# A change to a kernel

A Trainium2 kernel in raw Bass for eight cores. Each change is traced through the code before it is run; then its result is given, and at the end why.

## The inputs

From the reference program:

~~~python
kernel_name = 'mk_xattn_seq_d4_seqx_r4_e0c585'
~~~

The reference program's inputs, by name, type and shape, before any split over the cores:

~~~text
x: float32 [8, 256, 256]
ctx_1024: float32 [8, 256, 256]
mask_Bx1x1xS2_if1: int32 [8, 1, 1, 256]
mask_Bx1xSxS2_if1: int32 [8, 1, 256, 256]
L0_xattn_sa_wq: float32 [256, 256]
L0_xattn_sa_bq: float32 [256]
L0_xattn_sa_wk: float32 [256, 256]
L0_xattn_sa_bk: float32 [256]
L0_xattn_sa_wv: float32 [256, 256]
L0_xattn_sa_bv: float32 [256]
L0_xattn_sa_wo: float32 [256, 256]
L0_xattn_sa_bo: float32 [256]
L0_xattn_ca_wq: float32 [256, 256]
L0_xattn_ca_bq: float32 [256]
L0_xattn_ca_wk: float32 [256, 256]
L0_xattn_ca_bk: float32 [256]
L0_xattn_ca_wv: float32 [256, 256]
L0_xattn_ca_bv: float32 [256]
L0_xattn_ca_wo: float32 [256, 256]
L0_xattn_ca_bo: float32 [256]
L0_xattn_ffn_w1: float32 [1024, 256]
L0_xattn_ffn_b1: float32 [1024]
L0_xattn_ffn_w2: float32 [256, 1024]
L0_xattn_ffn_b2: float32 [256]
L0_xattn_ln1_g: float32 [256]
L0_xattn_ln1_b: float32 [256]
L0_xattn_ln2_g: float32 [256]
L0_xattn_ln2_b: float32 [256]
L0_xattn_ln3_g: float32 [256]
L0_xattn_ln3_b: float32 [256]
L1_xattn_e_wq: float32 [256, 256]
L1_xattn_e_wk: float32 [256, 256]
L1_xattn_e_wv: float32 [256, 256]
L1_xattn_e_wm: float32 [256, 256]
L1_xattn_e_w1: float32 [256, 512]
L1_xattn_e_w2: float32 [512, 256]
L1_xattn_e_g1: float32 [256]
L1_xattn_e_b1: float32 [256]
L1_xattn_e_g2: float32 [256]
L1_xattn_e_b2: float32 [256]
L1_xattn_d_wq0: float32 [256, 256]
L1_xattn_d_wk0: float32 [256, 256]
L1_xattn_d_wv0: float32 [256, 256]
L1_xattn_d_wm0: float32 [256, 256]
L1_xattn_d_wq1: float32 [256, 256]
L1_xattn_d_wk1: float32 [256, 256]
L1_xattn_d_wv1: float32 [256, 256]
L1_xattn_d_wm1: float32 [256, 256]
L1_xattn_d_w1: float32 [256, 512]
L1_xattn_d_w2: float32 [512, 256]
L1_xattn_d_g0: float32 [256]
L1_xattn_d_b0: float32 [256]
L1_xattn_d_g1: float32 [256]
L1_xattn_d_b1: float32 [256]
L1_xattn_d_g2: float32 [256]
L1_xattn_d_b2: float32 [256]
L2_xattn_sa_ln_g: float32 [256]
L2_xattn_sa_ln_b: float32 [256]
L2_xattn_sa_in_w: float32 [768, 256]
L2_xattn_sa_in_b: float32 [768]
L2_xattn_sa_out_w: float32 [256, 256]
L2_xattn_sa_out_b: float32 [256]
L2_xattn_ca_q_ln_g: float32 [256]
L2_xattn_ca_q_ln_b: float32 [256]
L2_xattn_ca_kv_ln_g: float32 [256]
L2_xattn_ca_kv_ln_b: float32 [256]
L2_xattn_ca_in_w: float32 [768, 256]
L2_xattn_ca_in_b: float32 [768]
L2_xattn_ca_out_w: float32 [256, 256]
L2_xattn_ca_out_b: float32 [256]
L2_xattn_moe_ln_g: float32 [256]
L2_xattn_moe_ln_b: float32 [256]
L2_xattn_router_w: float32 [8, 256]
L2_xattn_router_b: float32 [8]
L2_xattn_e_fc1_w: float32 [8, 1024, 256]
L2_xattn_e_fc1_b: float32 [8, 1024]
L2_xattn_e_fc2_w: float32 [8, 256, 1024]
L2_xattn_e_fc2_b: float32 [8, 256]
L3_xattn_mmha_wq: float32 [256, 256]
L3_xattn_mmha_wq_b: float32 [256]
L3_xattn_mmha_wk: float32 [256, 256]
L3_xattn_mmha_wk_b: float32 [256]
L3_xattn_mmha_wv: float32 [256, 256]
L3_xattn_mmha_wv_b: float32 [256]
L3_xattn_mmha_wo: float32 [256, 256]
L3_xattn_mmha_wo_b: float32 [256]
L3_xattn_mha_wq: float32 [256, 256]
L3_xattn_mha_wq_b: float32 [256]
L3_xattn_mha_wk: float32 [256, 256]
L3_xattn_mha_wk_b: float32 [256]
L3_xattn_mha_wv: float32 [256, 256]
L3_xattn_mha_wv_b: float32 [256]
L3_xattn_mha_wo: float32 [256, 256]
L3_xattn_mha_wo_b: float32 [256]
L3_xattn_ln1_g: float32 [256]
L3_xattn_ln1_b: float32 [256]
L3_xattn_ln2_g: float32 [256]
L3_xattn_ln2_b: float32 [256]
L3_xattn_ln3_g: float32 [256]
L3_xattn_ln3_b: float32 [256]
L3_xattn_ffn_w1: float32 [256, 1024]
L3_xattn_ffn_b1: float32 [1024]
L3_xattn_ffn_w2: float32 [1024, 256]
L3_xattn_ffn_b2: float32 [256]
~~~

## The kernel

This version passes the check below. Parts that the changes do not touch are left out, as marked.

~~~python
from contextlib import ExitStack
import numpy as np
import concourse.bass as bass
from concourse import mybir
F32 = mybir.dt.float32
F32R = mybir.dt.float32r
BF16 = mybir.dt.bfloat16
I32 = mybir.dt.int32
U32 = mybir.dt.uint32
ALU = mybir.AluOpType
ACT = mybir.ActivationFunctionType
AX = mybir.AxisListType
P = 128
B = 8
S = 256
D = 256
NT = S // P
NF = D // P
H = 16
DH = D // H
G = P // (2 * DH)
NE = 8
FE = 1024
# ... lines 24 to 28 left out
HALF = 64
FIRST, SECOND, GUARD, MASK_ROW, THIRD = 0, DH, 2 * DH, 2 * DH + 2, 3 * DH
# ... lines 31 to 34 left out
LB = P + P // LD
UNIT = 4 * NF * D
# ... lines 37 to 43 stand in the diff
ROWS = {"L0s": ["L0_xattn_sa_bv", "L0_xattn_sa_bo", "L0_xattn_ln1_g", "L0_xattn_ln1_b"],
        "L0c": ["L0_xattn_ca_bv", "L0_xattn_ca_bo", "L0_xattn_ln2_g", "L0_xattn_ln2_b"],
# ... lines 46 to 67 left out
for _n, _k in [(n, NF) for n in COLS] + [("L0_xattn_ffn_b1", 8), ("L3_xattn_ffn_b1", 8),
                                         ("experts", NE * FE // P), ("router_w", NF * NE), ("router_b", NE),
                                         ("iota", NE), ("key_ones", 1), ("query_ones", 1), ("even", 1), ("odd", 1), ("heads", 2 * 2 * G), ("ident", P),
                                         ("blocks", LB)]:
    COFF[_n] = _o
# ... lines 73 to 89 stand in the diff
    "L1c": dict(front=11, turned=3, queries=6, message=6, product=1),
    "L1df": dict(front=12, turned=3),
# ... lines 92 to 95 left out
def piece(x):
    return slice(x * PIECE, (x + 1) * PIECE)
class Mark:
    def __init__(self, sem, base):
        self.sem, self.base = sem, base
    def at(self, k):
        return self.sem, self.base + k
class Core:
    def __init__(self, nc, ctx, d):
        self.nc, self.ctx, self.d = nc, ctx, d
        sb = lambda n, s, t=F32: ctx.enter_context(nc.sbuf_tensor(n, s, t))
# ... lines 107 to 123 left out
        self.hi = [sb(f"w_hi{i}", [P, UNIT], F32R) for i in range(HI_SLOTS)]
        self.rows = [sb(f"rows{i}", [P, MAXROWS, D]) for i in range(ROW_SLOTS)]
        self.cols = sb("cols", [P, NCOLS])
        self.sel = sb("sel", [P, 4, G, P], F32R)
        self.ident = self.cols[:, COFF["ident"]:COFF["ident"] + P]
        self.ident_heads = self.ident.rearrange("p (g i x) -> p g i x", g=G, i=2)
        self.ident_bf = sb("ident_bf", [P, P], BF16)
        self.still = self.ident_bf[:, :].unsqueeze(1).broadcast_to([P, 2 * S // P, P])
        self.eps = sb("eps", [P, 1])
# ... lines 133 to 142 stand in the diff
        self.qh = sb("qh", [P, NF, S], F32R)
        self.ql = sb("ql", [P, NF, S], F32R)
        self.kh = sb("kh", [P, NF, S], F32R)
        self.kl = sb("kl", [P, NF, S], F32R)
        self.xh, self.xl = self.qh, self.ql
# ... lines 148 to 154 stand in the diff
        self.rcp_sums = sb("rcp_sums", [P, NF, NT, 2 * G])
        self.on = sb("on", [P, NF, S])
# ... lines 157 to 170 left out
        self.psum = ctx.enter_context(nc.psum_tensor("psum", [P, 8, 512], F32))
        self.unit_in = [self.mark(f"unit_in{i}", 0) for i in range(RING)]
        self.unit_done = {}
    def mark(self, name, k):
        if name not in self.sems:
            self.sems[name] = self.ctx.enter_context(self.nc.semaphore(name))
            self.counts[name] = 0
        m = Mark(self.sems[name], self.counts[name])
        self.counts[name] += k
        return m
    def keep_warm(self, pe, n, bank):
# ... lines 182 to 193 stand in the diff
        return self.psum[:, i, 0:S]
    def col(self, name, j=0):
        c = COFF[name] + j
        return self.cols[:, c:c + 1]
    def unit(self, name):
        return self.ring[UINDEX[name] % RING]
    def unit_ready(self, name):
        i = UINDEX[name]
        return self.unit_in[i % RING].sem, 16 * (i // RING + 1)
# ... lines 203 to 207 left out
class Turn:
    BANKS = 0, 2
    def __init__(self, c, src, ready, out, ln=None, by_tile=True, takes=1):
        self.c, self.src, self.ready, self.out, self.ln = c, src, ready, out, ln
        self.behind = [NT - 1 - t if by_tile else 0 for t in range(NT)]
        self.turned = c.mark("turned", NF)
        self.taken_a = c.mark("turn_taken_act", takes)
        self.taken_v = c.mark("turn_taken_dve", takes)
    def tensor(self, pe):
        c = self.c
        ready, last = self.ready
# ... lines 219 to 246 left out
    def __init__(self, c, src, ready, ln=None):
        super().__init__(c, src, ready, c.xT, ln, takes=1 if ln else 0)
        self.hi_a, self.hi_v = c.mark("turn_hi_act", 1 if ln else NF), c.mark("turn_hi_dve", 1 if ln else 0)
        self.lo = c.mark("turn_lo", NF)
# ... lines 251 to 301 left out
        self.c, self.src, self.from_ = c, src, ready
        self.r = Rstd(c)
        self.normed = c.mark("normed", NT)
        self.ready = self.normed.at(NT)
# ... lines 306 to 321 left out
class Finish:
    def __init__(self, c, kind, layer, state, state_ready, bias, g):
        self.c, self.kind, self.layer, self.state, self.from_, self.bias, self.g = c, kind, layer, state, state_ready, bias, g
# ... lines 325 to 327 left out
        self.ready = self.x_done.at(NT)
# ... lines 329 to 341 left out
    def vector(self, v):
# ... lines 343 to 350 left out
        src = out
        if self.kind == "post":
            src = [c.y[:, t, :] for t in range(NT)]
# ... lines 354 to 366 left out
        for t in range(NT):
            last = c.row(self.layer, self.g + 1) if self.kind == "post" else c.xb[:, t, :]
# ... lines 369 to 384 left out
class Attention:
    Q_BANK, K_BANK = (3, 0), (4, 5)
    SEL_K, SEL_Q = ((6, 7), (4, 5)), ((2, 3), (6, 7))
    ROW_BANKS, GUARD_BANK, COLUMN_BANK, PV_BANK = (0, 1, 2), 3, 4, 6
    LAST_BANK = 1
    BLOCKS = 2 * NF
    HALVES = 2
    UNITS = HALVES * NT
    def __init__(self, c, name, state_ready, bq, bk, kind, g, mask=None, ln=None, kvT=None, kv_ready=None, by_tile=True):
        self.c, self.name, self.bq, self.bk, self.mask = c, name, bq, bk, mask
        self.cross = kvT is not None
# ... lines 396 to 398 left out
        self.kvT, self.kv_ready = kvT if self.cross else c.xT, kv_ready
        n = self.BLOCKS
# ... lines 401 to 409 stand in the diff
        self.neg_rows, self.guards = mk("neg_rows", n), mk("guards", n)
# ... lines 411 to 418 stand in the diff
        self.ready = self.fin.ready
        c.unit_done[name] = self.fin.out_psum.at(NT)
        self.fill = None
# ... lines 422 to 427 stand in the diff
    def step(self, engine):
        if self.fill:
# ... lines 430 to 433 left out
    def q_proj(self, pe, f):
        project_features(self.c, pe, self.c.half(self.Q_BANK[f]), self.c.unit(self.name), 0, D, f, self.c.xT
                         ).then_inc(self.q_psum.sem, 1)
# ... lines 437 to 458 stand in the diff
        if mask is not None:
            part = mask[:, tile, :] if self.mask == "self" else mask[:, :]
            at = slice(0, S) if self.mask == "self" else slice(tile * P, (tile + 1) * P)
            m = pe.matmul(out[:, :, at], self.c.ident_bf[:, :], part.unsqueeze(1).broadcast_to([P, 2, at.stop - at.start]),
                          start=False, stop=True, skip_group_check=True)
# ... lines 464 to 470 stand in the diff
            pe.wait_ge(*self.maxed.at(n - rows + 1))
        elif n == 0:
# ... lines 473 to 493 stand in the diff
            for t in range(NT):
# ... lines 495 to 522 stand in the diff
            pe.wait_ge(*self.vx.at(2))
        if self.fill and b == self.BLOCKS // 2 and k == 0:
            pe.wait_ge(*self.fill_left)
        pe.wait_ge(*self.exps.at(self.UNITS * b + 2 * (k + 1)))
        for g in range(G):
            q = self.queries_of(k)
            m = pe.matmul(self.pv_psum(b, 2 * DH * g)[:, q], c.vx[:, k, f * G + g, i, :],
                          c.e[b % 2][:, k, g, q], start=k == 0, stop=k == NT - 1, tile_position=(0, 2 * DH * g),
                          skip_group_check=True)
        if k == NT - 1:
# ... lines 533 to 550 stand in the diff
        for t in range(NT):
            m = pe.matmul(self.sums_at(f)[:, t, i::2], c.pv_sb[:, f, i, t * P:(t + 1) * P], c.cols[:, a + i:a + 2 * G:2],
                          start=True, stop=True)
        if i:
            m.then_inc(self.sums_psum.sem, 1)
    def product(self, pe, f):
# ... lines 557 to 559 left out
        for t in range(NT):
            a = 3 * NF * D + f * D
            m = pe.matmul(c.half(2 * t), c.on[:, f, t * P:(t + 1) * P], w[:, a:a + D], start=f == 0, stop=f == NF - 1,
                          skip_group_check=True)
# ... lines 564 to 578 left out
    def tensor(self, pe):
# ... lines 580 to 599 left out
        c.keep_warm(pe, WARM[self.name]["split"], 2)
        if not self.cross:
# ... lines 602 to 625 stand in the diff
        c.keep_warm(pe, WARM[self.name]["rows2"], 5)
        self.score_rows(pe, 1, 1, 0)
        pe.wait_ge(*self.qx_a.at(NF))
# ... lines 629 to 633 left out
            self.step("tensor")
# ... lines 635 to 642 stand in the diff
            if b == 0 and not self.cross:
# ... lines 644 to 668 left out
                self.step("tensor")
# ... lines 670 to 685 stand in the diff
            self.next.context_keys(pe, 0)
# ... lines 687 to 691 left out
    def k_split(self, a, f):
        c = self.c
        a.wait_ge(*self.k_psum.at(f + 1))
        a.activation(c.kh[:, f, :], c.half(self.K_BANK[f]), ACT.Identity, bias=c.col(self.bk, f)).then_inc(self.k_hi.sem, 1)
    def q_split(self, a, f):
# ... lines 697 to 711 stand in the diff
            i = a.activation(c.qx[:, f, 0:n, :], self.stack_psum(self.SEL_Q[f][0], n), ACT.Copy)
        i.then_inc(self.qx_a.sem, 1)
    def stack_psum(self, bank, n):
        return self.c.psum[:, bank:bank + n // 2, :].rearrange("p a (g s) -> p (a g) s", s=S)
    def mine(self, f, all_tiles):
        return G if f or all_tiles else G // 2
    def scalar(self, a):
# ... lines 719 to 721 left out
        if self.norm:
# ... lines 723 to 740 stand in the diff
        for b in range(self.BLOCKS):
            if b >= 2:
                a.wait_ge(*self.pv.at(b - 1))
            for k in range(NT):
                for j in range(self.HALVES):
                    a.wait_ge(*self.keyed.at(self.UNITS * b + self.HALVES * k + j + 1))
                    bias = dict(bias=c.key_bias[:, k:k + 1]) if self.mask == "keys" else {}
# ... lines 748 to 755 left out
        if self.next:
# ... lines 757 to 765 stand in the diff
        a.activation(c.pv_sb[:, 1, 1, :], self.pv_psum(self.BLOCKS - 1), ACT.Copy).then_inc(self.weighted.sem, 1)
    def k_rest(self, v, f):
        c = self.c
        v.wait_ge(*self.k_hi.at(f + 1))
        v.scalar_tensor_tensor(c.kl[:, f, :], c.half(self.K_BANK[f]), c.col(self.bk, f), c.kh[:, f, :].bitcast(F32),
                               ALU.add, ALU.subtract).then_inc(self.k_lo.sem, 1)
    def q_rest(self, v, f):
        c = self.c
        v.wait_ge(*self.q_hi.at(f + 1))
        v.scalar_tensor_tensor(c.ql[:, f, :], c.half(self.Q_BANK[f]), c.col(self.bq, f), c.qh[:, f, :].bitcast(F32),
                               ALU.add, ALU.subtract).then_inc(self.q_lo.sem, 1)
    def spread_values(self, v):
# ... lines 778 to 780 left out
        src = c.bank(self.V_BANK).rearrange("p t (u x d) -> p t u x d", x=2, d=DH)
        bv = c.row(self.name, 0).rearrange("p (u x d) -> p u x d", x=2, d=DH)
        for x in range(2):
# ... lines 784 to 821 stand in the diff
        v.wait_ge(*self.sums_psum.at(f + 1))
        v.reciprocal(c.rcp_sums[:, f, :, :], self.sums_at(f)).then_inc(self.rcp.sem, 1)
        v.wait_ge(*self.rcp.at(f + 1))
        v.tensor_copy(c.rcp[:, f, :].rearrange("p (t h d) -> p t h d", t=NT, d=DH),
                      c.rcp_sums[:, f, :, :].unsqueeze(3).broadcast_to([P, NT, 2 * G, DH])).then_inc(self.rcp_spread.sem, 1)
# ... lines 827 to 841 stand in the diff
        self.multiply(v, 1)
    def vector(self, v):
# ... lines 844 to 849 left out
            self.norm.apply(v)
# ... lines 851 to 856 stand in the diff
                self.k_rest(v, f)
# ... lines 858 to 878 left out
        for _ in range(2):
# ... lines 880 to 899 left out
class FeedForward:
# ... lines 901 to 907 stand in the diff
        self.beside = None
        self.after = None
# ... lines 910 to 915 left out
        self.hi, self.lo = c.mark("hidden_hi", self.n), c.mark("hidden_lo", self.n)
        self.full_a, self.full_v = c.mark("hidden_act", self.n // 2), c.mark("hidden_dve", self.n // 2)
        self.fin = Finish(c, kind, name, state, state_ready, bias, g)
        self.ready = self.fin.ready
# ... lines 920 to 924 left out
    def split_ahead(self, pool, m):
        c = self.c
        w = c.unit(self.units[m])
        hi, lo = self.weights(m)
# ... lines 929 to 940 left out
    def tensor(self, pe):
# ... lines 942 to 950 left out
        for j in range(n):
# ... lines 952 to 954 left out
            columns = [slice(k * self.hidden + j * P, k * self.hidden + (j + 1) * P) for k in range(NF)]
# ... lines 956 to 1032 left out
        self.cross = context is not None
        mk = c.mark
# ... lines 1035 to 1045 left out
        self.ready = self.fin.ready
# ... lines 1047 to 1197 left out
        self.turned, self.taken = c.mark("normed_context_turned", 1), c.mark("normed_context_taken", NF)
        self.ready = self.taken.at(NF)
# ... lines 1200 to 1215 left out
class ContextLayers:
# ... lines 1217 to 1220 left out
        mk = lambda name, k: c.mark("context_" + name, k)
        self.psum, self.taken = mk("psum", self.STEPS), mk("taken", self.STEPS)
# ... lines 1223 to 1226 left out
        self.xb, self.scaled, self.done = mk("plus_bias", 2), mk("scaled", 2 * NT), mk("done", 2 * NT)
        self.ready = self.done.at(2 * NT)
        self.bank = c.bank(self.BANK)
# ... lines 1230 to 1354 left out
        for _ in range(4):
            yield
        v.wait_ge(*self.psum.at(5))
        psum = self.bank.rearrange("p a n -> p (a n)")[:, 0:NF * LB].rearrange("p (f n) -> p f n", f=NF)
# ... lines 1359 to 1395 left out
    def end(self, v, i):
# ... lines 1397 to 1410 left out
        for i, (out, mark) in enumerate(((self.kt, self.keys), (self.qT, self.queries))):
# ... lines 1412 to 1427 left out
class Experts:
    NB = FE // P // 2
    BANKS = (3, 4, 5, 1)
# ... lines 1431 to 1433 left out
    def __init__(self, c, state_ready, ln):
# ... lines 1435 to 1437 left out
        mk = c.mark
# ... lines 1439 to 1442 left out
        n = NE * self.NB
        self.hid_psum, self.gelu = mk("expert_hidden_psum", n), mk("gelu", 2 * n)
# ... lines 1445 to 1450 stand in the diff
        self.plan = {}
        counts = {}
        for e in range(NE):
            c.unit_done[f"E{e}1"], c.unit_done[f"E{e}2"] = self.hid_psum.at(self.NB * (e + 1)), self.out.at(e + 1)
            for m in range(2):
                ahead = e < self.AHEAD
                hi, lo = ("pool", "pool") if ahead else ("act", ("dve", "pool")[m])
# ... lines 1458 to 1468 left out
    def make_hi(self, eng, copy, e, m):
        c = self.c
        who, n, _, _ = self.plan[e, m]
        w, lo, hi = self.unit(e, m)
# ... lines 1473 to 1475 left out
    def make_lo(self, eng, e, m, at=slice(0, UNIT)):
        who_hi, n_hi, who, n = self.plan[e, m]
        w, lo, hi = self.unit(e, m)
# ... lines 1479 to 1481 left out
    def split_ahead(self, pool, e, m):
        who_hi, n_hi, who_lo, n_lo = self.plan[e, m]
        w, lo, hi = self.unit(e, m)
# ... lines 1485 to 1500 left out
        _, wl, wh = self.unit(e, 0)
# ... lines 1502 to 1513 left out
        _, wl, wh = self.unit(e, 1)
# ... lines 1515 to 1650 left out
    def gpsimd(self, pool):
        for e in range(self.AHEAD, NE):
            for m in range(2):
# ... lines 1654 to 1659 stand in the diff
    with ExitStack() as ctx:
        c = Core(nc, ctx, d)
        sb = lambda n, s, t=F32: ctx.enter_context(nc.sbuf_tensor(n, s, t))
# ... lines 1663 to 1687 left out
        set_up, mask_set, causal_set = c.mark("constants_set", 3), c.mark("masks_set", 5), c.mark("causal_set", 2)
# ... lines 1689 to 1695 stand in the diff
            if i >= RING:
                sp.wait_ge(*c.unit_done[UNITS[i - RING]])
            sp.dma_start(c.ring[i % RING][:, :], d["weights"][i]).then_inc(c.unit_in[i % RING].sem, 16)
        def load_rows(sp, i):
            name = RLAYERS[i]
            if i >= ROW_SLOTS:
                sp.wait_ge(*layers[RLAYERS[i - ROW_SLOTS]].ready)
            n = len(ROWS[name])
            sem = c.mark(f"rows_in{i % ROW_SLOTS}", 0).sem
            sp.dma_start(c.rows[i % ROW_SLOTS][:, 0:n, :],
                         d["rows"][ROFF[name]:ROFF[name] + n, :].partition_broadcast(P)).then_inc(sem, 16)
        class Start:
            def sync(self, sp):
                sp.dma_start(c.X[:, :, :], d["x"]).then_inc(x_in.sem, 16)
                half = UNIT // 2
                sp.dma_start(c.ring[0][:, 0:half], d["weights"][0][:, 0:half]).then_inc(first_in.sem, 16)
# ... lines 1712 to 1716 left out
            def scalar(self, a):
# ... lines 1718 to 1723 left out
                for which, row in KEY_PLACES:
                    a.activation(c.place(which, row), c.ident_heads, ACT.Copy).then_inc(sel_set[1].sem, 1)
# ... lines 1726 to 1732 left out
            def vector(self, v):
# ... lines 1734 to 1737 left out
                v.tensor_copy(c.ident_bf[:, :], c.ident).then_inc(set_up.sem, 1)
                v.wait_ge(*sel_zero.at(1))
                for which, row in QUERY_PLACES:
# ... lines 1741 to 1746 stand in the diff
                for vo in (c.vo, c.vo_ctx):
                    pool.memset(vo[:, :, :, P:LB], 1.0).then_inc(zeros.sem, 1)
# ... lines 1749 to 1751 left out
            def set_masks(self, v):
                v.wait_ge(*mask_in.at(64))
                for out, src in ((c.mask_q, mi[0]), (c.mask_k, mi[1])):
                    v.tensor_scalar(out[:, :, :], src[:, :, :], 0.0, MASKED, ALU.is_equal, ALU.mult).then_inc(mask_set.sem, 1)
                v.tensor_scalar(c.key_bias[:, :], kc, 0.0, MASKED * SCALE, ALU.is_equal, ALU.mult).then_inc(mask_set.sem, 1)
                v.tensor_scalar(c.key_row[:, 0:S], kr[:, 0:S], 0.0, None, ALU.is_equal).then_inc(mask_set.sem, 1)
                v.tensor_scalar(c.key_row[:, S:S + P], kr[:, S:S + P], 0.0, MASKED, ALU.is_equal, ALU.mult).then_inc(mask_set.sem, 1)
# ... lines 1759 to 1764 left out
            def take_context(self, a):
                a.wait_ge(*ctx_turned.at(1))
                a.activation(c.ctxT[:, :, :], c.bank(1), ACT.Copy).then_inc(ctx_taken.sem, 1)
            def double_context(self, pool):
                pool.wait_ge(*ctx_in.at(16))
                pool.tensor_tensor(c.C[:, :, :], c.ctx_in[:, :, :], c.ctx_in[:, :, :], ALU.add).then_inc(doubled.sem, 1)
                pool.wait_ge(*causal_in.at(32))
                for out, src in ((c.causal_q, causal[0]), (c.causal_k, causal[1])):
                    pool.tensor_copy(out[:, :], src).then_inc(causal_set.sem, 1)
# ... lines 1774 to 1776 left out
        def add(stage):
            stages.append(stage)
            return stage
        l0s = add(Attention(c, "L0s", x_in.at(16), "L0_xattn_sa_bq", "L0_xattn_sa_bk", "post", 2, mask="self", by_tile=False))
        ctxn = ContextNorm(c, ctx_taken.at(1))
        l0c = add(Attention(c, "L0c", l0s.ready, "L0_xattn_ca_bq", "L0_xattn_ca_bk", "post", 2, mask="keys",
                            kvT=c.ctxT, kv_ready=ctx_taken.at(1)))
# ... lines 1784 to 1790 stand in the diff
        l0s.fill_left, l0c.fill_left = context.taken.at(7), context.taken.at(context.STEPS - 1)
# ... lines 1792 to 1805 left out
        moe = add(Experts(c, l2c.ready, ln("L2_xattn_moe_ln")))
        l3s = add(Attention(c, "L3s", moe.ready, "L3_xattn_mmha_wq_b", "L3_xattn_mmha_wk_b", "pre", 0, mask="causal",
                            ln=ln("L3_xattn_ln1")))
# ... lines 1809 to 1814 stand in the diff
        l0s.ahead = [(l0f, 0), (l0f, 1)]
        l2s.ahead = [(moe, 0, 0), (moe, 0, 1)]
        l2c.ahead = [(moe, 1, 0), (moe, 1, 1)]
        l3s.ahead = [(l3f, 0), (l3f, 1)]
# ... lines 1819 to 1821 left out
        with nc.Block() as block:
            @block.sync
            def _(sp):
# ... lines 1825 to 1845 left out
            def _(pe):
# ... lines 1847 to 1852 left out
            def _(a):
# ... lines 1854 to 1857 left out
            def _(v):
# ... lines 1859 to 1862 left out
            def _(pool):
# ... lines 1864 to 1905 left out
    half = lambda rows: np.isin(np.arange(P) % HALF, rows).astype(np.float32).reshape(P, 1)
# ... lines 1907 to 1911 left out
    odd = (np.arange(P) // DH % 2).astype(np.float32).reshape(P, 1)
# ... lines 1913 to 1926 left out
        mask, keys = a["mask_Bx1xSxS2_if1"][b, 0], a["mask_Bx1x1xS2_if1"][b, 0, 0]
# ... lines 1928 to 1939 left out
~~~

## The check

Each version is built for the chip and then run in the instruction-level simulator with its race detector on. The run must end, and the outputs must be finite and agree with the reference within bounds. A version can fail by a data race, a semaphore race, a deadlock, NaN or inf, wrong values, a read of memory that it has not written, or a refusal by the build. The simulator fills memory that was never written with NaN and refuses most reads of bytes that still belong to an earlier tile.

## Change 1, to the kernel above

~~~diff
--- before.py
+++ after.py
@@ -37,7 +37,7 @@
 UNITS = ["L0s", "L0c", "L0f1", "L0f2", "L1e", "L1ef", "L1s", "L1c", "L1df", "L2s", "L2c"] + \
         [f"E{e}{m}" for e in range(NE) for m in "12"] + ["L3s", "L3c", "L3f1", "L3f2"]
 UINDEX = {n: i for i, n in enumerate(UNITS)}
-RING = 7
+RING = 6
 HI_SLOTS = 4
 PIECES = 8
 PIECE = UNIT // PIECES
@@ -73,17 +73,17 @@
     _o += _k
 NCOLS = _o
 WARM = {
-    "L0s": dict(front=0, turned=14, split=1, evac=6, guards=4, rows2=1, rows3=0, loop_start=0, columns=0, block=0, loop=0, end=3,
+    "L0s": dict(front=0, turned=14, split=1, evac=2, guards=4, rows2=1, rows3=0, loop_start=0, columns=0, loop=0, weighted=2,
                 sums=3, spread=3, product=3),
-    "L0c": dict(front=8, turned=3, split=2, evac=5, guards=5, rows2=2, rows3=0, loop_start=0, columns=1, block=2, loop=0, end=3,
+    "L0c": dict(front=8, turned=3, split=2, evac=1, guards=4, rows2=2, rows3=0, loop_start=0, columns=0, loop=0, weighted=2,
                 sums=3, spread=4, product=3),
-    "L2s": dict(front=24, turned=3, split=1, evac=5, guards=2, rows2=0, rows3=1, loop_start=2, columns=0, block=2, loop=2, end=3,
+    "L2s": dict(front=24, turned=3, split=1, evac=1, guards=2, rows2=1, rows3=1, loop_start=0, columns=0, loop=1, weighted=2,
                 sums=3, spread=3, product=3),
-    "L2c": dict(front=4, turned=3, split=2, evac=5, guards=6, rows2=2, rows3=0, loop_start=3, columns=0, block=2, loop=2, end=3,
-                sums=3, spread=4, product=4),
-    "L3s": dict(front=14, turned=3, split=1, evac=5, guards=2, rows2=1, rows3=0, loop_start=2, columns=0, block=2, loop=2, end=3,
+    "L2c": dict(front=4, turned=3, split=2, evac=1, guards=3, rows2=1, rows3=1, loop_start=0, columns=0, loop=1, weighted=2,
+                sums=3, spread=4, product=3),
+    "L3s": dict(front=14, turned=3, split=1, evac=1, guards=2, rows2=1, rows3=1, loop_start=0, columns=0, loop=1, weighted=2,
                 sums=3, spread=3, product=3),
-    "L3c": dict(front=4, turned=3, split=2, evac=5, guards=6, rows2=1, rows3=2, loop_start=3, columns=0, block=2, loop=2, end=3,
+    "L3c": dict(front=4, turned=3, split=2, evac=1, guards=3, rows2=1, rows3=1, loop_start=0, columns=0, loop=1, weighted=2,
                 sums=3, spread=4, product=3),
     "L0f": dict(front=14, turned=3),
     "L1s": dict(front=3, turned=2, queries=2, message=6, product=1),
@@ -133,10 +133,10 @@
         self.exps, self.big = two_kinds("exps_sb", [P, 4 * UNIT])
         tile = lambda i: self.big[:, i * UNIT:(i + 1) * UNIT]
         self.qx = tile(0).rearrange("p (f g s) -> p f g s", f=NF, g=G)
-        self.kx = tile(1).rearrange("p (f g s) -> p f g s", f=NF, g=G)
+        self.kx = [x.rearrange("p (f g s) -> p f g s", f=NF, g=G) for x in (tile(1), sb("kx_odd", [P, UNIT], F32R)[:, :])]
         self.e = [self.exps[:, (2 + i) * UNIT:(3 + i) * UNIT].rearrange("p (k g s) -> p k g s", k=NT, g=G) for i in range(2)]
         self.tile = lambda i: tile(i).rearrange("p (f s) -> p f s", s=S)
-        self.hid_hi = [self.tile(i) for i in range(2)]
+        self.hid_hi = [self.tile(1 - i) for i in range(2)]
         self.hid_lo = [self.tile(2 + i) for i in range(2)]
         self.hid_l0 = self.exps[:, 2 * UNIT:3 * UNIT].rearrange("p (f s) -> p f s", s=S)
         self.hid = sb("hid", [P, FE // P, S])
@@ -148,7 +148,6 @@
         self.vx = sb("vx", [P, NT, NF * G, 2, 2 * DH])
         self.pv_sb = sb("pv_sb", [P, NF, 2, S])
         self.picked = sb("picked", [P, NF, S])
-        self.picked_odd = sb("picked_odd", [P, S])
         self.neg = [sb(f"neg{i}", [P, NT, G]) for i in range(2)]
         self.negb = [sb(f"negb{i}", [P, NT, G, 3], BF16) for i in range(2)]
         self.rcp = sb("rcp", [P, NF, S])
@@ -182,12 +181,11 @@
         for _ in range(n):
             pe.matmul(self.psum[:, bank, :], self.ident_bf[:, :], self.still,
                       start=True, stop=True)
+    def other_half(self, i):
+        h = slice(HALF * (1 - i), HALF * (2 - i))
+        return self.kx[i][h, :, :, :].rearrange("p f g s -> p (f g s)").bitcast(F32)
     def place(self, which, row):
         return self.sel[:, which, :, :].rearrange("p g (i n) -> p g i n", i=2)[:, :, :, row:row + DH]
-    def hum(self, pe, n):
-        for _ in range(n):
-            pe.matmul(self.psum[0:2 * DH, Attention.GUARD_BANK, :], self.ident_bf[:, 0:2 * DH],
-                      self.still, start=True, stop=True, tile_position=(0, 0))
     def bank(self, i, a=2):
         return self.psum[:, i, :].rearrange("p (a n) -> p a n", a=a)
     def half(self, i):
@@ -401,9 +399,11 @@
         mk = c.mark
         self.q_psum, self.k_psum, self.v_psum = mk("q_psum", NF), mk("k_psum", NF), mk("v_psum", 1)
         self.q_hi, self.q_lo, self.k_hi, self.k_lo = mk("q_hi", NF), mk("q_lo", NF), mk("k_hi", NF), mk("k_lo", NF)
-        self.q_sel, self.k_sel = mk("q_stacked", NF), mk("k_stacked", NF)
+        self.q_sel, self.k_sel = mk("q_stacked", NF * G // 2), mk("k_stacked", NF * G // 2)
         self.qx_a, self.qx_v = mk("qx_act", NF), mk("qx_dve", 1)
-        self.kx_a, self.kx_v = mk("kx_act", NF), mk("kx_dve", 0 if self.cross else 1)
+        self.kx_a, self.kx_v = mk("kx_act", 3 if self.cross else 4), mk("kx_dve", 1)
+        self.kx_at = {(0, 0): (1, 0), (0, 1): (1, 1), (1, 0): (2, 1), (1, 1): (3, 1)} if self.cross else \
+                     {(0, 0): (1, 1), (0, 1): (2, 1), (1, 0): (3, 1), (1, 1): (4, 1)}
         self.vx = mk("values", 2)
         self.scores, self.maxed = mk("scores", self.UNITS * n), mk("maxed", self.UNITS * n)
         self.neg_hi, self.neg_lo = mk("neg_hi", n), mk("neg_lo", n)
@@ -411,8 +411,8 @@
         self.keyed, self.exps = mk("keyed_scores", self.UNITS * n), mk("exps", self.UNITS * n)
         self.pv, self.weighted, self.sums_psum = mk("pv", n), mk("weighted", 1), mk("sums_psum", NF)
         self.weighted_even = mk("weighted_even", 1)
-        self.weighted_first = mk("weighted_first", 1)
-        self.picked = mk("picked", 4)
+        self.weighted_odd = mk("weighted_odd", 1)
+        self.picked = mk("picked", 1 + NF)
         self.rcp, self.on = mk("reciprocal", NF), mk("normalised", NF)
         self.rcp_spread, self.rcp_psum = mk("reciprocal_spread", NF), mk("reciprocal_psum", NF)
         self.fin = Finish(c, kind, name, c.X, state_ready, 1, g)
@@ -422,6 +422,7 @@
         self.start = None
         self.next = None
         self.ahead = []
+        self.zeros = None
         self.masks = {"self": (c.mask_q, c.mask_k), "causal": (c.causal_q, c.causal_k)}.get(mask)
     def queries_of(self, k):
         return slice(k * P if self.mask == "causal" else 0, S)
@@ -437,22 +438,37 @@
     def v_proj(self, pe):
         project_tokens(self.c, pe, self.c.bank(self.V_BANK), self.c.unit(self.name), 2 * NF * D, self.kvT
                        ).then_inc(self.v_psum.sem, 1)
-    def stack(self, pe, banks, which, hi, lo, f, mask=None):
-        c = self.c
-        for g in range(G):
-            out = c.psum[:, banks[g // 2], (g % 2) * S:(g % 2 + 1) * S]
-            pe.matmul(out, c.sel[:, which, g, :], hi[:, f, :], start=True, stop=False)
-            m = pe.matmul(out, c.sel[:, which + 1, g, :], lo[:, f, :], start=False, stop=mask is None)
-            if mask is not None:
-                m = pe.matmul(out, mask[:, S:S + P], mask[:, 0:S], start=False, stop=True)
-        return m
+    def block(self, b):
+        return b % NF, b // NF
+    def keys_there(self, pe, f, i):
+        a, v = self.kx_at[f, i]
+        pe.wait_ge(*self.kx_a.at(a))
+        pe.wait_ge(*self.kx_v.at(v))
+    def stack(self, pe, banks, which, hi, lo, f, lo_ready, done, early, mask=None):
+        c = self.c
+        out = lambda g: c.psum[:, banks[g // 2], (g % 2) * S:(g % 2 + 1) * S]
+        def high(g):
+            pe.matmul(out(g), c.sel[:, which, g, :], hi[:, f, :], start=g % 2 == 0, stop=False, skip_group_check=True)
+        for g in range(early):
+            high(g)
+        pe.wait_ge(*lo_ready)
+        for bank in range(G // 2):
+            here = range(2 * bank, 2 * bank + 2)
+            for g in here:
+                if g >= early:
+                    high(g)
+            for g in here:
+                m = pe.matmul(out(g), c.sel[:, which + 1, g, :], lo[:, f, :], start=False, stop=mask is None, skip_group_check=True)
+                if mask is not None:
+                    m = pe.matmul(out(g), mask[:, S:S + P], mask[:, 0:S], start=False, stop=True, skip_group_check=True)
+            m.then_inc(done.sem, 1)
     def stack_k(self, pe, f):
-        pe.wait_ge(*self.k_lo.at(NF if f else 1))
+        pe.wait_ge(*self.k_hi.at(NF if f else 1))
         mask = self.c.key_row[0:1, :] if self.mask == "keys" else None
-        self.stack(pe, self.SEL_K[f], 2, self.c.kh, self.c.kl, f, mask).then_inc(self.k_sel.sem, 1)
+        self.stack(pe, self.SEL_K[f], 2, self.c.kh, self.c.kl, f, self.k_lo.at(NF if f else 1), self.k_sel, 0 if f else G, mask)
     def stack_q(self, pe, f):
-        pe.wait_ge(*self.q_lo.at(f + 1))
-        self.stack(pe, self.SEL_Q[f], 0, self.c.qh, self.c.ql, f).then_inc(self.q_sel.sem, 1)
+        pe.wait_ge(*self.q_hi.at(f + 1))
+        self.stack(pe, self.SEL_Q[f], 0, self.c.qh, self.c.ql, f, self.q_lo.at(f + 1), self.q_sel, G if f else G // 2)
     def scores_of(self, pe, out, lhs, rhs, mask, tile, seen):
         for x in range(2):
             m = pe.matmul(out[:, x, seen], lhs(x), rhs(x)[:, seen], start=x == 0, stop=mask is None, skip_group_check=True)
@@ -464,7 +480,7 @@
         return m
     def score_rows(self, pe, b, t, j):
         c = self.c
-        f, i = divmod(b, 2)
+        f, i = self.block(b)
         n = self.UNITS * b + self.HALVES * t + j
         rows = len(self.ROW_BANKS)
         if n >= rows:
@@ -473,21 +489,22 @@
             pe.wait_ge(*self.q_lo.at(NF))
             if self.cross:
                 pe.wait_ge(*self.vx.at(2))
-        if i == 0 and t == 0 and j == 0:
-            pe.wait_ge(*self.qx_a.at(f + 1))
-            pe.wait_ge(*self.kx_a.at(f + 1))
-            if f == 0:
-                pe.wait_ge(*self.qx_v.at(1))
-                pe.wait_ge(*self.kx_v.at(0 if self.cross else 1))
-        h = slice(HALF * i, HALF * (i + 1))
+            if self.zeros:
+                pe.wait_ge(*self.zeros)
+        if t == 0 and j == 0:
+            if i == 0:
+                pe.wait_ge(*self.qx_a.at(f + 1))
+                if f == 0:
+                    pe.wait_ge(*self.qx_v.at(1))
+            self.keys_there(pe, f, i)
         out = c.bank(self.ROW_BANKS[n % rows])
         mask = self.masks[0] if self.masks else None
         seen = slice(0, (t + 1) * P if self.mask == "causal" else S)
-        self.scores_of(pe, out, lambda x: c.qx[h, f, 2 * j + x, t * P:(t + 1) * P], lambda x: c.kx[h, f, 2 * j + x, :], mask, t, seen
+        self.scores_of(pe, out, lambda x: c.qx[:, f, 2 * j + x, t * P:(t + 1) * P], lambda x: c.kx[i][:, f, 2 * j + x, :], mask, t, seen
                        ).then_inc(self.scores.sem, 1)
     def guard_rows(self, pe, b):
         c = self.c
-        r = HALF * (b % 2) + GUARD
+        r = self.guard_row(b)
         pe.wait_ge(*self.guards.at(b))
         pe.wait_ge(*self.neg_lo.at(b + 1))
         for g in range(G):
@@ -495,28 +512,29 @@
                 m = pe.transpose(self.guard_psum(b)[:, g, t * P:(t + 1) * P], c.negb[b % 2][:, t, g, :], c.ident_bf[:, :],
                                  tile_position=(0, r))
         m.then_inc(self.neg_rows.sem, 1)
+    def guard_row(self, b):
+        return HALF * self.block(b)[1] + GUARD
     def guard_psum(self, b):
-        r = HALF * (b % 2) + GUARD
+        r = self.guard_row(b)
         return self.c.psum[r:r + 3, self.GUARD_BANK, :].bitcast(BF16).rearrange("p (g s) -> p g s", s=S)
     def score_columns(self, pe, b, k):
         c = self.c
-        f, i = divmod(b, 2)
-        h = slice(HALF * i, HALF * (i + 1))
+        f, i = self.block(b)
         mask = self.masks[1] if self.masks else None
         if k == 0:
             pe.wait_ge(*self.guards.at(b + 1))
         for j in range(self.HALVES):
             x = self.UNITS * b + self.HALVES * k + j
             if x < self.HALVES:
-                pe.wait_ge(*self.kx_a.at(NF))
+                self.keys_there(pe, 1, 1)
             else:
                 pe.wait_ge(*self.exps.at(x - 1))
             c.keep_warm(pe, WARM[self.name]["columns"], self.COLUMN_BANK + j)
-            self.scores_of(pe, c.bank(self.COLUMN_BANK + j), lambda x: c.kx[h, f, 2 * j + x, k * P:(k + 1) * P],
-                           lambda x: c.qx[h, f, 2 * j + x, :], mask, k, self.queries_of(k)).then_inc(self.keyed.sem, 1)
+            self.scores_of(pe, c.bank(self.COLUMN_BANK + j), lambda x: c.kx[i][:, f, 2 * j + x, k * P:(k + 1) * P],
+                           lambda x: c.qx[:, f, 2 * j + x, :], mask, k, self.queries_of(k)).then_inc(self.keyed.sem, 1)
     def values(self, pe, b, k):
         c = self.c
-        f, i = divmod(b, 2)
+        f, i = self.block(b)
         if b == 0 and k == 0:
             pe.wait_ge(*self.qx_a.at(NF))
         if b == 0 and not self.cross:
@@ -533,18 +551,19 @@
             m.then_inc(self.pv.sem, 1)
     def pv_psum(self, b, row=None):
         rows = slice(0, P) if row is None else slice(row, row + 2 * DH)
-        f, i = divmod(b, 2)
+        f, i = self.block(b)
         if b == self.BLOCKS - 1:
             return self.c.psum[rows, self.LAST_BANK, 0:S]
-        return self.c.psum[rows, self.PV_BANK + f, i * S:(i + 1) * S]
+        return self.c.psum[rows, self.PV_BANK + i, f * S:(f + 1) * S]
     def sums(self, pe, f, i):
         c = self.c
-        if f == 0:
-            pe.wait_ge(*self.weighted_first.at(1))
+        if f == 0 and i == 0:
+            pe.wait_ge(*self.weighted_even.at(1))
+            pe.wait_ge(*self.picked.at(1))
+        elif f == 0:
+            pe.wait_ge(*self.weighted_odd.at(1))
+        elif i == 0:
             pe.wait_ge(*self.picked.at(2))
-        elif i == 0:
-            pe.wait_ge(*self.weighted_even.at(1))
-            pe.wait_ge(*self.picked.at(3))
         else:
             pe.wait_ge(*self.weighted.at(1))
         a = COFF["heads"] + i * 2 * G
@@ -602,24 +621,24 @@
             self.stack_k(pe, 0)
         self.stack_q(pe, 0)
         if self.cross:
+            self.keys_there(pe, 0, 1)
+            self.stack_q(pe, 1)
             pe.wait_ge(*self.vx.at(2))
-        c.keep_warm(pe, WARM[self.name]["evac"], 1 if self.cross else 4)
+        else:
+            self.stack_k(pe, 1)
+        pe.wait_ge(*self.q_lo.at(NF))
+        c.keep_warm(pe, WARM[self.name]["evac"], 0)
         if self.start:
             for mark in self.start.ready:
                 pe.wait_ge(*mark)
         for n in range(len(self.ROW_BANKS)):
             self.score_rows(pe, 0, *divmod(n, self.HALVES))
         if not self.cross:
-            self.stack_k(pe, 1)
-        pe.wait_ge(*self.kx_a.at(1))
-        pe.wait_ge(*self.kx_v.at(0 if self.cross else 1))
-        if self.cross:
+            self.keys_there(pe, 0, 1)
             self.stack_q(pe, 1)
         self.score_rows(pe, 0, 1, 1)
-        if not self.cross:
-            self.stack_q(pe, 1)
         self.score_rows(pe, 1, 0, 0)
-        pe.wait_ge(*self.kx_a.at(NF))
+        self.keys_there(pe, 1, 1)
         c.keep_warm(pe, WARM[self.name]["guards"], 5)
         self.guard_rows(pe, 0)
         self.score_rows(pe, 1, 0, 1)
@@ -635,8 +654,6 @@
         c.keep_warm(pe, WARM[self.name]["loop_start"], 5)
         for b in range(self.BLOCKS - 1):
             ahead = b + 2 < self.BLOCKS
-            if b:
-                c.hum(pe, WARM[self.name]["block"])
             self.score_columns(pe, b, 0)
             if ahead:
                 self.score_rows(pe, b + 2, 0, 0)
@@ -670,16 +687,16 @@
         last = self.BLOCKS - 1
         self.score_columns(pe, last, 0)
         self.values(pe, last - 1, 0)
-        for i in range(2):
-            self.sums(pe, 0, i)
         self.values(pe, last - 1, 1)
-        c.hum(pe, WARM[self.name]["end"])
         self.score_columns(pe, last, 1)
+        self.sums(pe, 0, 0)
+        self.sums(pe, 0, 1)
+        self.values(pe, last, 0)
+        c.keep_warm(pe, WARM[self.name]["weighted"], self.GUARD_BANK)
+        self.sums(pe, 1, 0)
         self.spread_reciprocals(pe, 0)
-        self.values(pe, last, 0)
-        self.sums(pe, 1, 0)
+        self.values(pe, last, 1)
         self.product(pe, 0)
-        self.values(pe, last, 1)
         c.keep_warm(pe, WARM[self.name]["sums"], 5)
         self.sums(pe, 1, 1)
         if self.next:
@@ -697,15 +714,25 @@
         c = self.c
         a.wait_ge(*self.q_psum.at(f + 1))
         a.activation(c.qh[:, f, :], c.half(self.Q_BANK[f]), ACT.Identity, bias=c.col(self.bq, f)).then_inc(self.q_hi.sem, 1)
-    def k_stacked(self, a, f):
-        c = self.c
-        a.wait_ge(*self.k_sel.at(f + 1))
+    def k_stacked(self, a, f, i):
+        c = self.c
         n = self.mine(f, self.cross)
-        a.activation(c.kx[:, f, 0:n, :], self.stack_psum(self.SEL_K[f][0], n), ACT.Identity, bias=c.col("key_ones")).then_inc(self.kx_a.sem, 1)
+        a.wait_ge(*self.k_sel.at(2 * f + n // 2))
+        h = self.half(i)
+        a.activation(c.kx[i][h, f, 0:n, :], self.stack_psum(self.SEL_K[f][0], n)[h], ACT.Identity, bias=c.col("key_ones")[h]
+                     ).then_inc(self.kx_a.sem, 1)
+    def k_second(self, a):
+        c = self.c
+        h = self.half(1)
+        a.wait_ge(*self.k_sel.at(2))
+        a.activation(c.kx[1][h, 0, :, :], self.stack_psum(self.SEL_K[0][0], G)[h], ACT.Identity, bias=c.col("key_ones")[h]
+                     ).then_inc(self.kx_a.sem, 1)
+    def half(self, i):
+        return slice(HALF * i, HALF * (i + 1))
     def q_stacked(self, a, f):
         c = self.c
-        a.wait_ge(*self.q_sel.at(f + 1))
         n = self.mine(f, False)
+        a.wait_ge(*self.q_sel.at(2 * f + n // 2))
         if self.mask == "keys":
             i = a.activation(c.qx[:, f, 0:n, :], self.stack_psum(self.SEL_Q[f][0], n), ACT.Identity, bias=c.col("query_ones"))
         else:
@@ -723,18 +750,21 @@
             self.norm.scalar(a)
         self.turn.scalar(a)
         if self.cross:
-            self.k_stacked(a, 0)
+            self.k_stacked(a, 0, 0)
         for f in range(NF):
             self.q_split(a, f)
             if not self.cross:
                 self.k_split(a, f)
         if not self.cross:
-            self.k_stacked(a, 0)
+            self.k_stacked(a, 0, 0)
         self.q_stacked(a, 0)
+        if not self.cross:
+            self.k_second(a)
         if self.start:
             self.start.take_context(a)
-        self.k_stacked(a, 1)
+        self.k_stacked(a, 1, 0)
         self.q_stacked(a, 1)
+        self.k_stacked(a, 1, 1)
         self.take_guards(a, 0)
         for _ in range(2):
             self.step("scalar")
@@ -757,9 +787,9 @@
             self.next.k_split(a, 0)
         self.fin.scalar(a)
     def take_guards(self, a, b):
-        r = HALF * (b % 2) + GUARD
+        r = self.guard_row(b)
         a.wait_ge(*self.neg_rows.at(b + 1))
-        a.activation(self.c.qx[r:r + 3, b // 2, :, :], self.guard_psum(b), ACT.Copy).then_inc(self.guards.sem, 1)
+        a.activation(self.c.qx[r:r + 3, self.block(b)[0], :, :], self.guard_psum(b), ACT.Copy).then_inc(self.guards.sem, 1)
     def take_weighted(self, a):
         c = self.c
         a.wait_ge(*self.pv.at(self.BLOCKS))
@@ -784,38 +814,44 @@
             v.tensor_tensor(c.vx[:, :, :, x, x * DH:(x + 1) * DH], src[:, :, :, x, :],
                             bv[:, :, x, :].unsqueeze(1).broadcast_to([P, NT, H // 2, DH]), ALU.add
                             ).then_inc(self.vx.sem, 1)
+    def keys_second(self, v):
+        c = self.c
+        h = self.half(1)
+        v.wait_ge(*self.k_sel.at(2))
+        v.tensor_scalar(c.kx[1][h, 0, :, :], self.stack_psum(self.SEL_K[0][0], G)[h], c.col("key_ones")[h], None, ALU.add
+                        ).then_inc(self.kx_v.sem, 1)
     def stacked(self, v):
         c = self.c
         if not self.cross:
-            v.wait_ge(*self.k_sel.at(1))
-            v.tensor_scalar(c.kx[:, 0, 2:4, :], c.bank(self.SEL_K[0][1]), c.col("key_ones"), None, ALU.add).then_inc(self.kx_v.sem, 1)
-        v.wait_ge(*self.q_sel.at(1))
+            h = self.half(0)
+            v.wait_ge(*self.k_sel.at(2))
+            v.tensor_scalar(c.kx[0][h, 0, 2:4, :], c.bank(self.SEL_K[0][1])[h], c.col("key_ones")[h], None, ALU.add
+                            ).then_inc(self.kx_v.sem, 1)
+        v.wait_ge(*self.q_sel.at(2))
         if self.mask == "keys":
             i = v.tensor_scalar(c.qx[:, 0, 2:4, :], c.bank(self.SEL_Q[0][1]), c.col("query_ones"), None, ALU.add)
         else:
             i = v.tensor_copy(c.qx[:, 0, 2:4, :], c.bank(self.SEL_Q[0][1]))
         i.then_inc(self.qx_v.sem, 1)
-    def take_first(self, v):
-        c = self.c
-        v.wait_ge(*self.pv.at(2))
-        v.tensor_copy(c.pv_sb[:, 0, :, :], c.bank(self.PV_BANK)).then_inc(self.weighted_first.sem, 1)
     def take_even(self, v):
         c = self.c
+        v.wait_ge(*self.pv.at(NF))
+        v.tensor_copy(c.pv_sb[:, :, 0, :], c.bank(self.PV_BANK)).then_inc(self.weighted_even.sem, 1)
+    def pick_even(self, v):
+        c = self.c
+        v.tensor_scalar(c.picked[:, :, :], c.bank(self.PV_BANK), c.col("even"), None, ALU.mult).then_inc(self.picked.sem, 1)
+    def take_odd(self, v):
+        c = self.c
         v.wait_ge(*self.pv.at(self.BLOCKS - 1))
-        v.tensor_copy(c.pv_sb[:, 1, 0, :], self.pv_psum(self.BLOCKS - 2)).then_inc(self.weighted_even.sem, 1)
-    def pick_even(self, v, f):
-        c = self.c
-        v.wait_ge(*self.pv.at(2 * f + 1))
-        v.wait_ge(*self.picked.at(2 * f))
-        v.tensor_scalar(c.picked_odd[:, :], self.pv_psum(2 * f), c.col("even"), None, ALU.mult).then_inc(self.picked.sem, 1)
+        v.tensor_copy(c.pv_sb[:, 0, 1, :], self.pv_psum(self.BLOCKS - 2)).then_inc(self.weighted_odd.sem, 1)
     def pick_odd(self, v, f):
         c = self.c
-        v.wait_ge(*self.pv.at(2 * f + 2))
-        v.wait_ge(*self.picked.at(2 * f + 1))
         if f:
             v.wait_ge(*self.weighted.at(1))
-        src = c.pv_sb[:, f, 1, :] if f else self.pv_psum(1)
-        v.scalar_tensor_tensor(c.picked[:, f, :], src, c.col("odd"), c.picked_odd[:, :], ALU.mult, ALU.add
+        else:
+            v.wait_ge(*self.picked.at(1))
+        src = c.pv_sb[:, f, 1, :] if f else self.pv_psum(self.BLOCKS - 2)
+        v.scalar_tensor_tensor(c.picked[:, f, :], src, c.col("odd"), c.picked[:, f, :], ALU.mult, ALU.add
                                ).then_inc(self.picked.sem, 1)
     def reciprocals(self, v, f):
         c = self.c
@@ -827,15 +863,14 @@
     def multiply(self, v, f):
         c = self.c
         v.wait_ge(*self.rcp_psum.at(f + 1))
-        v.wait_ge(*self.picked.at(2 * f + 2))
+        v.wait_ge(*self.picked.at(f + 2))
         v.tensor_tensor(c.on[:, f, :], c.picked[:, f, :], c.psum[:, self.PV_BANK + f, S:2 * S], ALU.mult).then_inc(self.on.sem, 1)
     def normalise(self, v):
-        self.take_first(v)
-        self.pick_even(v, 0)
+        self.take_even(v)
+        self.pick_even(v)
+        self.take_odd(v)
         self.pick_odd(v, 0)
         self.reciprocals(v, 0)
-        self.take_even(v)
-        self.pick_even(v, 1)
         self.multiply(v, 0)
         self.reciprocals(v, 1)
         self.pick_odd(v, 1)
@@ -851,6 +886,7 @@
         self.turn.vector(v)
         if self.cross:
             self.spread_values(v)
+            self.keys_second(v)
         for f in range(NF):
             self.q_rest(v, f)
             if not self.cross:
@@ -901,7 +937,7 @@
     BANKS = (1, 3, 4, 5, 6, 7)
     def __init__(self, c, name, units, hi_slots, hidden, state, state_ready, b1, kind, bias, g, ln=None, full=None):
         self.full = c.hid if full is None else full
-        self.hid_hi, self.hid_lo = c.tile(0), c.tile(1)
+        self.hid_hi, self.hid_lo = c.tile(0), c.tile(3)
         self.banks = len(self.BANKS)
         self.place_left = None
         self.fill = None
@@ -1445,6 +1481,7 @@
         self.hid_hi, self.hid_lo = mk("expert_hidden_hi", n), mk("expert_hidden_lo", n)
         self.out, self.last_first = mk("expert_out_psum", NE), mk("last_expert_first_tile", 1)
         self.mixed = mk("mixed", NT * (NE + 1))
+        self.zeros = mk("keys_zero_again", PIECES)
         self.ready = self.mixed.at(NT * (NE + 1))
         self.hi_done = [{who: mk(f"w{m + 1}_hi_{who}", 0) for who in ("act", "pool")} for m in range(2)]
         self.lo_done = [{who: mk(f"w{m + 1}_lo_{who}", 0) for who in ("dve", "pool")} for m in range(2)]
@@ -1654,6 +1691,11 @@
                 if self.plan[e, m][2] == "pool":
                     for x in range(PIECES):
                         self.make_lo(pool, e, m, piece(x))
+        pool.wait_ge(self.lo_done[1]["pool"].sem, self.plan[NE - 1, 1][3])
+        pool.wait_ge(*self.out.at(NE - 1))
+        for x in range(PIECES):
+            pool.memset(self.c.other_half(0)[:, piece(x)], 0.0).then_inc(self.zeros.sem, 1)
+        pool.wait_ge(*self.zeros.at(PIECES))
     def sync(self, sp):
         pass
 def program(nc, d):
@@ -1689,7 +1731,7 @@
         sel_set = [c.mark(f"{n}_selection_set", 3) for n in ("query", "key")]
         sel_zero = c.mark("selections_zero", 1)
         ctx_turned, ctx_taken = c.mark("given_context_turned", 1), c.mark("given_context_taken", 1)
-        zeros = c.mark("zeros_set", 5)
+        zeros = c.mark("zeros_set", 7)
         doubled = c.mark("context_doubled", 1)
         layers = {}
         def load_unit(sp, i):
@@ -1741,6 +1783,10 @@
                     v.tensor_copy(c.place(which, row), c.ident_heads).then_inc(sel_set[0].sem, 1)
             def gpsimd(self, pool):
                 pool.memset(c.sel[:, :, :, :].bitcast(F32), 0.0).then_inc(sel_zero.sem, 1)
+                pool.wait_ge(*sel_zero.at(1))
+                for i in range(2):
+                    pool.memset(c.other_half(i), 0.0).then_inc(zeros.sem, 1)
+                    pool.wait_ge(*zeros.at(i + 1))
                 pool.memset(c.vx[:, :, :, :, :], 1.0).then_inc(zeros.sem, 1)
                 for i in range(2):
                     pool.memset(c.negb[i][:, :, :, :], 0.0).then_inc(zeros.sem, 1)
@@ -1784,7 +1830,7 @@
         l0s.next, l0s.start = l0c, start
         start.first_ready = first_in.at(16)
         start.selected = [m.at(3) for m in sel_set]
-        start.ready = (mask_set.at(5), zeros.at(5), ctx_taken.at(1))
+        start.ready = (mask_set.at(5), zeros.at(7), ctx_taken.at(1))
         context = ContextLayers(c, doubled.at(1))
         l0f = add(FeedForward(c, "L0f", ("L0f1", "L0f2"), (0, 1), 1024, c.X, l0c.ready, "L0_xattn_ffn_b1", "post", 0, 1, full=c.hid_l0))
         fill = dict.fromkeys(("tensor", "scalar", "vector", "gpsimd"))
@@ -1809,6 +1855,7 @@
         l3c = add(Attention(c, "L3c", l3s.ready, "L3_xattn_mha_wq_b", "L3_xattn_mha_wk_b", "pre", 0,
                             ln=ln("L3_xattn_ln2"), kvT=c.ctxT, kv_ready=ctx_taken.at(1)))
         l3s.next = l3c
+        l3s.zeros = moe.zeros.at(PIECES)
         l3f = add(FeedForward(c, "L3f", ("L3f1", "L3f2"), (0, 1), 1024, c.X, l3c.ready, "L3_xattn_ffn_b1", "pre", 0, 0,
                               ln=ln("L3_xattn_ln3")))
         stored = c.mark("stored", 16 * NT)
~~~

### Trace

1. Hunks in order.
   - RING goes 7 to 6, and the WARM counts and keys change (`block`, `end` out, `weighted` in).
   - `c.kx` becomes a list: `tile(1)` and a new `kx_odd`. Expert `hid_hi` is swapped to tile(1), tile(0). `picked_odd` is removed.
   - `other_half` is added and `hum` removed. The `q_stacked`, `k_stacked`, `kx_act`, `kx_dve` and `picked` counts change.
   - `block(b)` becomes (b % 2, b // 2). `stack` increments once per bank and starts its high part early.
   - Scores contract over 128 partitions. PV, sums, picks and the tail order change.
   - FeedForward `hid_lo` goes to tile(3). Experts re-zeroes part of tile(1), Start zeroes two halves, and L3s gets `zeros`.

2. Space and ring. UNIT = 4·2·256 = 2048 fp32 = 8 KiB. `kx_odd` adds 8 KiB, one ring slot frees 8 KiB and `picked_odd` frees 1 KiB, so the total falls. Can the smaller ring deadlock? Unit i waits for unit i-6. The units present from the start are 0 to 5, that is L0s through L1ef. L1s (6) needs L0s. L2s.ahead needs E01, E02 (11, 12), which wait for L1ef and L1s. L2c.ahead needs 13, 14, which wait for L1c and L1df. E31 (17) waits for E01. L3s (27) waits for E51 (21). Each awaited unit is used by an earlier stage. Which units ContextLayers reads, and the SP order, are left out; WARM has no L1e or L1ef entry, which fits their being the context's units 4 and 5.

3. Counts. G = 4, so each `stack` increments twice and two f give 4 = `NF * G // 2`. Key copies when not cross: ACT does (0,0), `k_second`, (1,0), (1,1) = 4, DVE one. Cross: ACT does (0,0), (1,0), (1,1) = 3, DVE `keys_second` = 1. The table `kx_at` matches: not cross (0,1) needs ACT 2; cross (0,1) needs DVE 1. `k_stacked` waits at 2f + n//2: not cross f=0 takes n=2, value 1, bank 6 only; cross value 2; f=1 value 4. `picked`: one `pick_even` plus two `pick_odd` = 3 = 1 + NF. All agree.

4. `stack` start flags. In each bank g even has start=True and clears the whole bank's bits; g odd has start=False and finds clear bits, so it overwrites (the Trainium skill's PSUM page on one `first_mm` per bank). The lo parts then add. For q f=0, early = 2 writes only bank 2 before q_lo. Bank 3, which is Q_BANK[0] and still read by `q_rest`, is written after `pe.wait_ge(*lo_ready)`. For k f=1 early = 0, because banks 4, 5 are K_BANK. For k f=0 the banks are 6, 7, not K_BANK. For q f=1 (banks 6, 7) the call follows `keys_there(0, 1)` in both branches, so both readers of the f=0 keys are done. These hold.

5. ACT and DVE together on banks 6, 7: ACT reads [0:64] and DVE [64:128] in cross. Not cross, DVE reads [0:64] of bank 7 while ACT first reads bank 6, then [64:128] of both. Different quadrants of a bank may be accessed at once by the skill's PSUM page, so no collision.

6. Front order, not cross. PE issues stack_k 0, stack_q 0, stack_k 1, waits q_lo 2, and warms bank 0 (Q_BANK[1], now free). Rows 0, 1, 2 use banks 0, 1, 2 after qx_a 1, qx_v 1, kx_a 1, kx_v 1; bank 2's reader is qx_a 1. ACT goes k(0,0), q 0, k_second, k(1,0), q 1, k(1,1). `keys_there(0,1)` needs ACT 2, whose inputs k_sel 2 and q_sel 1 are already issued. Then stack_q 1 lets ACT finish. No cycle. Cross: DVE `keys_second` before `q_rest` needs k_sel 2, and ACT already needs the same before `q_split`; the call of stack_k there is left out.

7. Full contraction. Is the other half of kx zero at each read? L0s: Start memsets both halves and `start.ready` holds `zeros.at(7)`: 2 + vx 1 + negb 2 + vo 2 = 7. Attention writes kx[0] only in [0:64] and kx[1] only in [64:128]. FeedForward now uses tile(0) and tile(3), with tile(2) for `hid_l0`, so tile(1) survives. tile(3) is e[1]; the preceding attention's values are finished before its state is ready. Experts do overwrite tile(1), handled next.

8. Expert re-zero. Pool waits `self.out.at(NE - 1)` = 7, expert 6 done. If `hid_hi` is indexed by expert parity (the line is left out), expert 6 uses hid_hi[0] = tile(1) and expert 7 uses tile(0), which explains the swap. Eight memsets of 256 columns cover 2048 and give `zeros` 8. L3s waits for it before its first row score. L3s's ACT and DVE key copies touch only [0:64] of that tile. Fits. L3c needs no repeat.

9. Guard rows. PE now reads all 128 partitions of qx. b=0 writes rows 32..34 of f=0, b=1 those of f=1, b=2 rows 96..98 of f=0. score_rows(2) follows score_columns(0,0), which waits guards 1; score_rows(3) follows guards 2. Can take_guards(2) overlap score_columns(0,1), which now reads rows 96..98? take_guards(2) waits neg_rows 3, set by a PE transpose that needs block 2's maxima. Matmuls complete in program order, so this closes if guard_rows(2) is issued after score_columns(0,1). That call is left out; its dependence on all row scores of block 2 makes the later position natural. Values in foreign guard rows meet zero keys and are finite.

10. Tail. PV places are unchanged: b=0, 1 in bank 6, b=2 in bank 7, b=3 in bank 1. `take_even` at pv 2 copies bank 6 into pv_sb[:, :, 0], halves being f: right. `take_odd` at pv 3 takes (f0, i1). PE issues values(2,1) before the waits on it. sums(0,0) waits weighted_even and picked 1; sums(1,0) waits picked 2. Would sums(1,0), now ahead of spread_reciprocals(0), collide with DVE reading sums_at(0)? `sums_at` is left out; the picked waits, which match releases of bank 6 and bank 7 and no data need, point to separate banks 6 and 7. The warm in bank 3 comes after guards 4, and the removed `hum` wrote bank 3 after sums(0), so sums_at(0) is not there. product(0) waits multiply(0), which needs picked 2 and rcp_psum 1, both reachable. multiply(1) needs picked 3, met by pick_odd(1).

11. In-place `picked`: pick_odd(0) waits picked 1, and f=1 inherits that wait. The operand in0 is PSUM or pv_sb, so there is one PSUM tensor at most.

12. Forecast. No fault was found in the printed lines. The riskiest new access is the 128-partition read of `kx[0]`, whose upper half the experts overwrite; `l3s.zeros = moe.zeros.at(PIECES)` with the wait in `score_rows` closes it. The remaining doubt is guard_rows(2), `sums_at` and left-out users of tile(1). The version is expected to pass.

Verdict before the run: it passes the check (chance of passing: 77 in 100).

### Result

The version passed the check. It also gave the right result on a Trainium2 chip.

## Why change 1 passed

A near version failed with a data race:

~~~text
PsumBankConflict: PSUM bank conflict (core 0): PE WRITE(psum) and the earlier DVE READ(psum) both use PSUM bank 5, partitions 0-31, and nothing orders them: the earlier instruction is DVE instruction #12 and engine PE is only synchronized with DVE instructions through #10.
[cut]
~~~

From that version to this one (the hunks that bear on the fault; 3 others are left out):

~~~diff
--- before.py
+++ after.py
@@ -445,23 +445,29 @@
         pe.wait_ge(*self.kx_a.at(a))
         pe.wait_ge(*self.kx_v.at(v))
-    def stack(self, pe, banks, which, hi, lo, f, lo_ready, done, mask=None):
+    def stack(self, pe, banks, which, hi, lo, f, lo_ready, done, early, mask=None):
         c = self.c
         out = lambda g: c.psum[:, banks[g // 2], (g % 2) * S:(g % 2 + 1) * S]
-        for g in range(G):
+        def high(g):
             pe.matmul(out(g), c.sel[:, which, g, :], hi[:, f, :], start=g % 2 == 0, stop=False, skip_group_check=True)
+        for g in range(early):
+            high(g)
         pe.wait_ge(*lo_ready)
-        for g in range(G):
-            m = pe.matmul(out(g), c.sel[:, which + 1, g, :], lo[:, f, :], start=False, stop=mask is None, skip_group_check=True)
-            if mask is not None:
-                m = pe.matmul(out(g), mask[:, S:S + P], mask[:, 0:S], start=False, stop=True, skip_group_check=True)
-            if g % 2:
-                m.then_inc(done.sem, 1)
+        for bank in range(G // 2):
+            here = range(2 * bank, 2 * bank + 2)
+            for g in here:
+                if g >= early:
+                    high(g)
+            for g in here:
+                m = pe.matmul(out(g), c.sel[:, which + 1, g, :], lo[:, f, :], start=False, stop=mask is None, skip_group_check=True)
+                if mask is not None:
+                    m = pe.matmul(out(g), mask[:, S:S + P], mask[:, 0:S], start=False, stop=True, skip_group_check=True)
+            m.then_inc(done.sem, 1)
     def stack_k(self, pe, f):
         pe.wait_ge(*self.k_hi.at(NF if f else 1))
         mask = self.c.key_row[0:1, :] if self.mask == "keys" else None
-        self.stack(pe, self.SEL_K[f], 2, self.c.kh, self.c.kl, f, self.k_lo.at(NF if f else 1), self.k_sel, mask)
+        self.stack(pe, self.SEL_K[f], 2, self.c.kh, self.c.kl, f, self.k_lo.at(NF if f else 1), self.k_sel, 0 if f else G, mask)
     def stack_q(self, pe, f):
         pe.wait_ge(*self.q_hi.at(f + 1))
-        self.stack(pe, self.SEL_Q[f], 0, self.c.qh, self.c.ql, f, self.q_lo.at(f + 1), self.q_sel)
+        self.stack(pe, self.SEL_Q[f], 0, self.c.qh, self.c.ql, f, self.q_lo.at(f + 1), self.q_sel, G if f else G // 2)
     def scores_of(self, pe, out, lhs, rhs, mask, tile, seen):
         for x in range(2):
~~~

The easiest place to break is `stack_k(1)`. It writes banks 4 and 5 (`SEL_K[1]`), which are also `K_BANK`, the source that DVE's `k_rest` still reads. `k_hi` shows only that ACT has finished with those banks.

The near version issued the high part for all four g straight after `pe.wait_ge(*self.k_hi.at(NF if f else 1))`. This version passes `0 if f else G` as `early`, so every write of `stack_k(1)` follows `pe.wait_ge(*lo_ready)`, here `k_lo.at(NF)`. The old kernel had the same protection, waiting for `k_lo` before any write.

The near run's message fits. DVE runs `q_rest(0)`, `k_rest(0)`, `q_rest(1)`, `k_rest(1)`, so DVE #12 is likely `k_rest(1)` reading bank 5. #10 is then `k_rest(0)`, which `stack_k(0)` orders through `k_lo.at(1)`. The message does not name the lines.

In a cross block `stack_q(0)` has the same hazard in bank 3. There `early` is `G // 2`, so only bank 2 is written ahead of `q_lo`. When the block is not cross, the wait for `k_lo.at(1)` in `stack_k(0)` already covers it, because DVE runs `q_rest(0)` before `k_rest(0)`.

The rule comes from the message and the Trainium skill's PSUM page: two engines on one bank and quadrant must be ordered.

The trace in hindsight. The forecast was right. Step 4 decided it: `early` is 0 for the second keys "because banks 4, 5 are K_BANK", and bank 3 is written after `lo_ready`. These are among the accesses that separate the near version from this one.

One sentence of step 2 is too broad: E31 waits for E01, which is used earlier in the same Experts stage and not in an earlier stage. The counts 4, 3 and 1 for the key copies, 7 for the zeros, 3 for `picked` and 256 columns per memset all recount.

Step 2 (the context's units), step 6 (cross `stack_k`), step 8 (expert parity), step 9 (`guard_rows(2)`) and step 10 (`sums_at`) rested on left-out lines. The simulator pass settles that no checked conflict arises there, without showing those lines. The chip run separately gave the right result.

To carry over. When part of a matmul group is moved ahead of a wait, list for each bank it writes every engine that still reads that bank's former contents. Check that the waits left before the first write cover all of them, since the high copy's semaphore says nothing about the remainder's read.
